# A change to a kernel

A Trainium2 kernel in Tile. Each change is traced through the code before it is run; then its result is given, and at the end why.

## The inputs

The reference program's inputs, by name, type and shape:

~~~text
x: float32 [1250, 512]
src: int32 [21250]
dst: int32 [21250]
edge_attr_64: float32 [21250, 64]
L0_gnn_Wq: float32 [512, 2048]
L0_gnn_bq: float32 [2048]
L0_gnn_Wk: float32 [512, 2048]
L0_gnn_bk: float32 [2048]
L0_gnn_Wv: float32 [512, 2048]
L0_gnn_bv: float32 [2048]
L0_gnn_Wskip: float32 [512, 2048]
L0_gnn_bskip: float32 [2048]
L0_gnn_Wlin: float32 [2048, 512]
L0_gnn_blin: float32 [512]
L0_gnn_gamma: float32 [512]
L0_gnn_beta: float32 [512]
L0_ffn_gate_w: float32 [4, 512]
L0_ffn_thr_w: float32 [1, 512]
L0_ffn_fc1_w: float32 [4, 512, 512]
L0_ffn_lora_A: float32 [4, 512, 16]
L0_ffn_lora_B: float32 [4, 16, 512]
L0_ffn_fc2_w: float32 [4, 512, 512]
L1_gnn_u: float32 [1, 16]
L1_gnn_W1: float32 [576, 1024]
L1_gnn_b1: float32 [1024]
L1_gnn_W2: float32 [1024, 512]
L1_gnn_b2: float32 [512]
L1_ffn_Wq: float32 [512, 512]
L1_ffn_bq: float32 [512]
L1_ffn_Wk: float32 [512, 512]
L1_ffn_bk: float32 [512]
L1_ffn_Wv: float32 [512, 512]
L1_ffn_bv: float32 [512]
L1_ffn_Wo: float32 [512, 512]
L1_ffn_bo: float32 [512]
L1_ffn_g1: float32 [512]
L1_ffn_beta1: float32 [512]
L1_ffn_g2: float32 [512]
L1_ffn_beta2: float32 [512]
L1_ffn_Wg: float32 [512, 8]
L1_ffn_bg: float32 [8]
L1_ffn_W1: float32 [8, 512, 256]
L1_ffn_b1: float32 [8, 256]
L1_ffn_W2: float32 [8, 256, 512]
L1_ffn_b2: float32 [8, 512]
~~~

## The kernel

This version passes the check below. Parts that the changes do not touch are left out, as marked.

~~~python
import math
from contextlib import ExitStack
import concourse.bass as bass
import concourse.tile as tile
from concourse import mybir
from concourse._compat import with_exitstack
from concourse.bass import ds
from concourse.masks import make_identity
F32 = mybir.dt.float32
F16 = mybir.dt.float16
I32 = mybir.dt.int32
AF = mybir.ActivationFunctionType
OP = mybir.AluOpType
AX = mybir.AxisListType
PSUM = bass.MemoryType.PSUM
DRAM = bass.MemoryType.DRAM
P = 128
N = 1250
D = 512
NB = 10
NP = NB * P
# ... lines 22 to 25 left out
WR = 16
NW = NP // WR
WC = 3
# ... lines 29 to 31 left out
NG = NW // 2
# ... lines 33 to 35 left out
BIG = 1e30
EPS = 1e-5
SA = 4.0
SW = 32.0
SP = 4096.0
# ... lines 41 to 46 left out
def body(ctx: ExitStack, tc: tile.TileContext, A, out, dbg=None):
# ... lines 48 to 51 left out
    dram = ctx.enter_context(tc.tile_pool(name="dram", bufs=1, space=DRAM))
    psum_es = ctx.enter_context(ExitStack())
    psum = psum_es.enter_context(tc.tile_pool(name="psum", bufs=2, space=PSUM))
    small = ctx.enter_context(tc.tile_pool(name="small", bufs=4))
    def bank(tag, name):
        return psum.tile([P, 512], F32, name=name, tag=tag, bufs=2)
    def split(hi, lo, src, scale):
        first = nc.scalar.activation(hi, src, AF.Copy, scale=float(scale))
        nc.vector.scalar_tensor_tensor(lo, src, float(scale), hi, op0=OP.mult, op1=OP.subtract)
        return first
# ... lines 62 to 68 left out
    def split_bias(hi, lo, src, bias):
        nc.scalar.activation(hi, src, AF.Identity, bias=bias)
        nc.vector.scalar_tensor_tensor(lo, src, bias, hi, op0=OP.add, op1=OP.subtract)
    def split_relu(hi, lo, src):
        nc.scalar.activation(hi, src, AF.Relu)
        nc.vector.scalar_tensor_tensor(lo, src, 0.0, hi, op0=OP.max, op1=OP.subtract)
    def mm3(ps, lh, ll, rh, rl, start, stop):
        nc.tensor.matmul(ps, lh, rh, start=start, stop=False)
        nc.tensor.matmul(ps, lh, rl, start=False, stop=False)
        nc.tensor.matmul(ps, ll, rh, start=False, stop=stop)
    minus_half = consts.tile([P, 1], F32)
    nc.vector.memset(minus_half, -0.5)
    def ln_stats(src, eps, tag, n=P):
        st = small.tile([P, 6], F32, name="st", tag=tag + "st")
        nc.vector.bn_stats(st[:n], src)
        mv = small.tile([P, 2], F32, name="mv", tag=tag + "mv")
        nc.vector.bn_aggr(mv[:n], st[:n])
        ve = small.tile([P, 1], F32, name="ve", tag=tag + "ve")
        nc.vector.tensor_scalar(ve[:n], mv[:n, 1:2], float(eps), None, op0=OP.add)
        rs = small.tile([P, 1], F32, name="rs", tag=tag + "rs")
        nc.gpsimd.tensor_tensor(rs[:n], ve[:n], minus_half[:n], op=OP.pow)
        return mv[:n, 0:1], rs[:n]
    def layernorm(dst, src, eps, tag, n=P):
        mu, rs = ln_stats(src, eps, tag, n)
        nc.vector.tensor_scalar(dst, src, mu, rs, op0=OP.subtract, op1=OP.mult)
    def norm_affine(dst, src, gamma, add, eps, tag, n=P, tmp=None):
        mu, rs = ln_stats(src, eps, tag, n)
        tmp = dst if tmp is None else tmp
        nc.vector.scalar_tensor_tensor(tmp, src, mu, gamma, op0=OP.subtract, op1=OP.mult)
        nc.vector.scalar_tensor_tensor(dst, tmp, rs, add, op0=OP.mult, op1=OP.add)
# ... lines 99 to 234 left out
    def fold(x, s, es):
# ... lines 236 to 239 left out
        tmp = wes.enter_context(tc.tile_pool(name="ftmp", bufs=1, side="right"))
        fes = wes.enter_context(ExitStack())
        one = fes.enter_context(tc.tile_pool(name="f1", bufs=1))
        two = fes.enter_context(tc.tile_pool(name="f2", bufs=2))
        man = wes.enter_context(ExitStack())
        man.enter_context(tc.manual_schedule())
        loaded, pieces = [], []
        live = Ctx()
        live.n = 0
# ... lines 249 to 258 left out
        def piece():
            assert not full()
            w, r, k, n, eye = loaded.pop(0)
            if w.t is None:
                w.t = spl.tile([P, 2, 4, D], F16, name="wspl", tag="spl")
                live.n += 1
            if eye:
                for q in range(n):
                    c = k + q
                    nc.vector.tensor_tensor(r[:, q, c * P:(c + 1) * P], r[:, q, c * P:(c + 1) * P], ident, op=OP.add)
            split(w.t[:, 0, k:k + n], w.t[:, 1, k:k + n], r[:, :n], SW)
            w.done = k + n
            ahead()
# ... lines 272 to 284 left out
        def columns():
# ... lines 286 to 291 left out
            bb = one.tile([P, 4, 4], F32, name="bb")
# ... lines 293 to 325 left out
        def norm_rows(b):
# ... lines 327 to 331 left out
            if b > 0:
                yr = two.tile([P, 2, D], F16, name="yr", bufs=3)
# ... lines 334 to 356 left out
        def alone(b):
# ... lines 358 to 362 left out
            nc.vector.scalar_tensor_tensor(ut, pr[:, :4], 1.0 / (SA * SW * math.sqrt(D)), x.cst, op0=OP.mult, op1=OP.add)
# ... lines 364 to 369 left out
        def rows(wl, h, brow):
            pb = bank("S", "pbr")
# ... lines 372 to 383 left out
        for k in range(4):
            for w, n in zip(qk[0], ("wqT", "wkT")):
                pieces.append((w, A[n], 0, k, 1, False))
# ... lines 387 to 396 left out
        next(ew)
# ... lines 398 to 401 left out
        def st():
            norm_stats(next(stats))
        def nr():
            norm_rows(next(norms))
        def ed():
            next(ew)
        def wi():
            next(wins)
# ... lines 410 to 413 left out
        for c, beside in enumerate(((st,), (ed, st), (columns,), (piece,))):
# ... lines 415 to 419 left out
        run(piece)
        for i in range(4):
            split(G[0][:, 0, i], G[0][:, 1, i], pgs[i], 1.0 / SW)
        vecs(*qk[0], 0)
        retire(*qk[0])
        beside = {1: ((piece, st), (piece, st), (piece, st), (piece, st), (st, st, st, norm_scales)),
                  2: ((wi, piece), (norm_shifts, piece, nr), (piece, nr, wi), (piece, nr), (nr, nr, ed)),
                  3: ((piece, nr), (piece, nr), (piece, nr), (piece, nr), (nr, nr, lora))}
        run(piece, piece, ed, wi, st)
# ... lines 429 to 453 left out
        split(cf[:, 0], cf[:, 1], pc[:64], 1.0 / SW)
# ... lines 455 to 460 left out
        nc.vector.tensor_scalar(brow, brow, SA * SW, None, op0=OP.mult)
        blocks = iter(range(NB))
        def more():
            if len(loaded) and not full():
                piece()
            b = next(blocks, None)
# ... lines 467 to 473 left out
        for q in range(4):
            s.tnext(q)
            piece()
        psk = [bank(t, "psk") for t in ("t", "t", "z", "z")]
        for h in range(4):
# ... lines 479 to 481 left out
            if h == 1:
                for g in range(2):
                    s.turn(g)
# ... lines 485 to 498 left out
        for i in range(4):
            split(x.sk[:, 0, i], x.sk[:, 1, i], psk[i], 1.0 / SW)
        split(x.brs[:, 0], x.brs[:, 1], brow, 1.0)
        wes.close()
    def counts(tmp, b, gsrc):
        cn = tmp.tile([P, 1], F32, name="cn")
        nc.vector.tensor_scalar(cn, gsrc[:, 2 * EA:], 1.0, None, op0=OP.max)
        nc.vector.reciprocal(cn, cn)
# ... lines 507 to 510 left out
        bb = slice(b * P, (b + 1) * P)
        nc.vector.tensor_tensor(gsrc[:, :EA], gsrc[:, :EA], gsrc[:, EA:2 * EA], op=OP.add)
        gh = tmp.tile([P, P], F16, name="gh")
        nc.scalar.activation(gh[:, :EA], gsrc[:, :EA], AF.Copy, scale=cn)
        nc.vector.scalar_tensor_tensor(gh[:, EA:], gsrc[:, :EA], cn, gh[:, :EA], op0=OP.mult, op1=OP.subtract)
        nc.sync.dma_start(ghd[bb, :], gh)
# ... lines 517 to 533 left out
    EPA = EPS * (SA * SW) ** 2
    def sparse(es, x):
# ... lines 536 to 539 left out
        U = one.tile([P, NG], F32, name="U")
# ... lines 541 to 545 left out
        TT = [one.tile([P, 2, 4, 8, WR, 4], F16, name="TT0")]
        xts = s.xts = [one.tile([P, 8, P], F16, name=f"xts{i}") for i in range(3)]
        XG = []
# ... lines 549 to 565 left out
        def load_u():
            uv = ud.rearrange("(g w d) h -> w (d h) g", w=2, d=WR)
            for w in range(2):
                nc.sync.dma_start(U[w * 64:w * 64 + 64], uv[w])
        def load_dst(b, slot=None):
# ... lines 571 to 579 left out
        def turn(g):
            nc.sync.dma_start_transpose(XT[g % 2].rearrange("p w c k e -> p (w c k) e"), XG[g % 4][:WP].rearrange("p w c n -> p (w c n)"))
        def tnext(q):
# ... lines 583 to 592 left out
            for m in range(4):
                h, j = divmod(4 * k + m, 4)
                src = ps[:, m * P:(m + 1) * P].rearrange("p (w d) -> p w d", d=WR)
                split_bias(t[:, 0, j, :, :, h], t[:, 1, j, :, :, h], src, TB[:, h, j:j + 1])
        def soft(g):
            t = TT[g // 4 % 2]
            ps = bank("S", "pS")
# ... lines 600 to 606 left out
            nc.vector.tensor_scalar(pe, DB[g % 2], rid[:, g:g + 1], -BIG, op0=OP.not_equal, op1=OP.mult)
            mx = small.tile([P, 1], F32, name="mx")
            nc.vector.tensor_tensor_reduce(pe, ps[:, :WE], pe, op0=OP.add, op1=OP.max, scale=1.0, scalar=-BIG, accum_out=mx)
            nm = small.tile([P, 1], F32, name="nm")
            nc.vector.tensor_scalar(nm, mx, -SC, 1e20, op0=OP.mult, op1=OP.min)
            eb = small.tile([P, 1], F32, name="eb")
            uu = U[:, g:g + 1]
            nc.vector.tensor_scalar(eb, nm, uu, uu, op0=OP.subtract, op1=OP.add)
            den = small.tile([P, 1], F32, name="den")
            nc.scalar.activation(pe, pe, AF.Exp, bias=eb, scale=SC, accum_out=den)
            rc = small.tile([P, 1], F32, name="rc")
            nc.vector.tensor_scalar(den, den, 1e-30, 1.0 / SP, op0=OP.max, op1=OP.mult)
            nc.vector.reciprocal(rc, den)
            p2 = ph
            pv = pe.rearrange("p (c e) -> p c e", c=WC)
            nc.scalar.activation(p2[:, 0, :, :WP], pv, AF.Copy, scale=rc)
            nc.vector.scalar_tensor_tensor(p2[:, 1, :, :WP], pv, rc, p2[:, 0, :, :WP], op0=OP.mult, op1=OP.subtract)
        def turn_p(g):
            nc.sync.dma_start_transpose(PTT[g % 2].rearrange("p a c n -> p (a c) n"), ph.rearrange("p a c n -> p (a c n)"))
        def loop():
            with ExitStack() as es:
                one = es.enter_context(tc.tile_pool(name="l1", bufs=1))
                two = es.enter_context(tc.tile_pool(name="l2", bufs=2))
                es.enter_context(tc.manual_schedule())
                XG.append(one.tile([P, 2, WC, 2 * D], F16, name="xg3"))
                TT.append(one.tile([P, 2, 4, 8, WR, 4], F16, name="TT1"))
# ... lines 633 to 635 left out
                def zgroup(g):
                    pt = PTT[g % 2]
                    ps = bank("z", "pz")
                    for c in range(WC):
                        for a, k in ((0, 0), (0, 1), (1, 0)):
                            for w in range(2):
                                ww = slice(w * 64, w * 64 + 64)
# ... lines 643 to 645 left out
                    split(ZR[g][:, 0], ZR[g][:, 1], ps, 1.0 / SP)
                def turn_z(g):
                    nc.sync.dma_start_transpose(ZT[g // 4 % 2][:, :, g % 4], ZR.pop(g).rearrange("p a n -> p (a n)"))
# ... lines 649 to 653 left out
                def outpart(b, h):
# ... lines 655 to 660 left out
                    if h == 3:
                        biases(ps, GT.pop(b), x.brs)
                        nc.gpsimd.tensor_tensor(FIN[b], FIN[b], bet, op=OP.add)
                def last(b):
                    ps, OUT[b] = PO.pop(b), FIN.pop(b)
                    norm_affine(OUT[b], ps, gam, OUT[b], EPA, "a", tmp=ps)
                def put(b):
                    nc.sync.dma_start(xad[b * P:(b + 1) * P, :], OUT.pop(b))
# ... lines 669 to 672 left out
                at = one.tile([P, AC, 2 * EA + 1], F16, name="at")
                nc.vector.memset(at[:, :, 2 * EA:], 1.0)
                WI, WA, RV, GT, OD = {}, {}, {}, {}, {}
                def attr_load(q):
# ... lines 677 to 680 left out
                    if k == 0:
                        RV[b] = nc.sync.value_load(x.sta[0:1, b:b + 1], min_val=0, max_val=E - w * P)
                        WI[b] = two.tile([P, AWIN[0]], I32, name="wi")
# ... lines 684 to 688 left out
                def attr_prep(q):
# ... lines 690 to 694 left out
                    if k == 0:
                        wf = two.tile([P, AWIN[0]], F32, name="wf")
                        nc.vector.tensor_scalar(wf[:, :w], WI[b][:, :w], float(-b * P), None, op0=OP.add)
                        WI[b] = wf
                    split(at[:, :n, :EA], at[:, :n, EA:2 * EA], WA[q][:, :n], SA)
# ... lines 700 to 702 left out
                def attrs(q):
# ... lines 704 to 707 left out
                    pg = bank("z", "pG")
                    for c in range(n):
                        nc.tensor.matmul(pg[:, :2 * EA + 1], OD[q][:, c], at[:, c], start=c == 0, stop=c == n - 1)
                    if k == 0:
                        GT[b] = one.tile([P, 2 * EA + 1], F32, name="gt")
                        nc.vector.tensor_copy(GT[b], pg[:, :2 * EA + 1])
                    else:
                        nc.vector.tensor_tensor(GT[b], GT[b], pg[:, :2 * EA + 1], op=OP.add)
# ... lines 716 to 721 left out
                for g in range(4 * NB + 6):
# ... lines 723 to 729 left out
                    if g + 2 < NG:
                        turn(g + 2)
# ... lines 732 to 742 left out
                    if k == 1 and 0 < b <= NB:
                        GT[b - 1] = turn_sel(two, GT[b - 1])
# ... lines 745 to 757 left out
        s.turn, s.tnext, s.soft, s.turn_p, s.loop = turn, tnext, soft, turn_p, loop
        return s
    def dense(x):
        with ExitStack() as es:
# ... lines 762 to 771 left out
            for b in range(NB):
# ... lines 773 to 775 left out
                def chunk(e0, k):
# ... lines 777 to 784 left out
                    split(at[:k, :EA], at[:k, EA:2 * EA], ca[:k], SA)
# ... lines 786 to 792 left out
                    for o, n in NSL:
                        ps = bank("S", "pF")
# ... lines 795 to 805 left out
                nc.vector.tensor_scalar(z, acc[:, :N], 0.0, -BIG, op0=OP.is_equal, op1=OP.mult)
                nc.scalar.activation(lt, acc[:, :N], AF.Ln, bias=tiny)
                nc.vector.scalar_tensor_tensor(lt, lt, 1.0 / SC, z, op0=OP.mult, op1=OP.add)
                nc.sync.dma_start(Ls[b * P:(b + 1) * P], lt)
                nc.sync.dma_start(Gs[b * P:(b + 1) * P], acc[:, N:])
        with ExitStack() as es:
            one = es.enter_context(tc.tile_pool(name="q1", bufs=1))
            two = es.enter_context(tc.tile_pool(name="q2", bufs=2))
            U = one.tile([P, NB, 4], F32, name="qU")
            nc.sync.dma_start(U, ud.rearrange("(b p) h -> p b h", p=P))
# ... lines 816 to 823 left out
            for h in range(4):
                for b in range(NB):
                    bb = slice(b * P, (b + 1) * P)
                    t = two.tile([P, 2, 4, P], F16, name="qT")
                    for j in range(4):
                        ps = bank("t", "qpT")
                        for c in range(4):
                            mm3(ps[:, :P], x.G[h][:, 0, c, j * P:(j + 1) * P], x.G[h][:, 1, c, j * P:(j + 1) * P],
                                xh[:, c, bb], xl[:, c, bb], c == 0, c == 3)
                        split_bias(t[:, 0, j], t[:, 1, j], ps[:, :P], x.TB[:, h, j:j + 1])
                    L = one.tile([P, N], F32, name="qL")
                    nc.sync.dma_start(L, Ls[bb])
                    m3 = small.tile([P, 3], F32, name="m3")
                    for k, (n0, n) in enumerate(NSL):
                        ps = bank("S", "qpS")
                        for j in range(4):
                            mm3(ps[:, :n], t[:, 0, j], t[:, 1, j], xh[:, j, n0:n0 + n], xl[:, j, n0:n0 + n], j == 0, j == 3)
                        nc.vector.tensor_tensor_reduce(L[:, n0:n0 + n], ps[:, :n], L[:, n0:n0 + n], op0=OP.add, op1=OP.max,
                                                       scale=1.0, scalar=-BIG, accum_out=m3[:, k:k + 1])
# ... lines 843 to 845 left out
                    nc.vector.tensor_scalar(nm, mx, -SC, 1e20, op0=OP.mult, op1=OP.min)
                    eb = small.tile([P, 1], F32, name="eb")
                    uu = U[:, b, h:h + 1]
                    nc.vector.tensor_scalar(eb, nm, uu, uu, op0=OP.subtract, op1=OP.add)
                    den = small.tile([P, 1], F32, name="den")
                    nc.scalar.activation(L, L, AF.Exp, bias=eb, scale=SC, accum_out=den)
                    rc = small.tile([P, 1], F32, name="rc")
                    nc.vector.tensor_scalar(den, den, 1e-30, 1.0 / SP, op0=OP.max, op1=OP.mult)
                    nc.vector.reciprocal(rc, den)
                    nc.scalar.activation(ph[:, 0, :N], L, AF.Copy, scale=rc)
                    nc.vector.scalar_tensor_tensor(ph[:, 1, :N], L, rc, ph[:, 0, :N], op0=OP.mult, op1=OP.subtract)
# ... lines 857 to 860 left out
                    for i in range(4):
                        xc = two.tile([P, NB, 2, P], F16, name="qxc")
# ... lines 863 to 868 left out
                        split(zt[:, 0, i], zt[:, 1, i], ps[:, :P], 1.0 / SP)
                    ps = bank("fo", "qpo")
                    for i in range(4):
                        if h == 0:
                            mm3(ps, xh[:, i, bb], xl[:, i, bb], x.sk[:, 0, i], x.sk[:, 1, i], i == 0, False)
                        mm3(ps, zt[:, 0, i], zt[:, 1, i], x.W[h][:, 0, i], x.W[h][:, 1, i], h > 0 and i == 0, i == 3 and h < 3)
                    acc = two.tile([P, D], F32, name="qacc")
                    if h > 0:
                        nc.sync.dma_start(acc, skd[bb, :])
                    if h == 3:
                        gt = two.tile([P, 2 * EA + 1], F32, name="qgt")
                        nc.sync.dma_start(gt, Gs[bb])
                        biases(ps, turn_sel(two, counts(two, b, gt)), x.brs)
                    if h == 0:
                        nc.scalar.activation(acc, ps, AF.Copy)
                    else:
                        nc.vector.tensor_tensor(acc, acc, ps, op=OP.add)
                    if h < 3:
                        nc.sync.dma_start(skd[bb, :], acc)
                    else:
                        xi = load_x(two, b, "qx")
                        nc.vector.tensor_tensor(xi, xi, bet, op=OP.add)
                        norm_affine(acc, acc, gam, xi, EPA, "a")
                        nc.sync.dma_start(xad[bb, :], acc)
# ... lines 893 to 896 left out
    late = ctx.enter_context(tc.tile_pool(name="late", bufs=1, side="right"))
# ... lines 898 to 900 left out
    yT = late.tile([P, 2, 4, NP], F16)
# ... lines 902 to 917 left out
    x4d = dram.tile([NP, D], F32, name="x4d")
    xcd = dram.tile([NP, D], F32, name="xcd")
    yd = dram.tile([NP, D], F32, name="yd")
    ymd = dram.tile([MT * P, D], F32, name="ymd")
    def load_w(pool, raws, name, src, nk, width, scale=SW, t=None, tag="rw"):
# ... lines 923 to 925 left out
        for k0 in range(0, nk, step):
# ... lines 927 to 930 left out
            if width > 512:
                for n0 in range(0, width, 512):
                    split(t[:, 0, k0, n0:n0 + 512], t[:, 1, k0, n0:n0 + 512], rr[:, 0, n0:n0 + 512], scale)
            else:
                w = 512 // width
                for k in range(k0, k1, w):
                    split(t[:, 0, k:k + w], t[:, 1, k:k + w], rr[:, k - k0:k - k0 + w], scale)
# ... lines 938 to 946 left out
    def rows2(pool, o, src, scale):
        q, n = o.shape[1], o.shape[2]
        r = pool.tile([q, n], F32, name="r2f", tag=f"r2f{q}_{n}")
        nc.sync.dma_start(r, src.rearrange("(q n) -> q n", n=n) if len(src.shape) == 1 else src)
        t = pool.tile([q, 2, n], F16, name="r2h", tag=f"r2h{q}_{n}")
        split(t[:, 0], t[:, 1], r, scale)
        for k in range(2):
            nc.sync.dma_start(o[k:k + 1], t[:, k])
    def norm_T(b, pool):
        y = pool.tile([P, D], F32, name="yn")
        layernorm(y, xs[:, b], EPS, "n")
        yr = pool.tile([P, 2, D], F16, name="yr")
        split(yr[:, 0], yr[:, 1], y, SA)
        nc.sync.dma_start_transpose(yT[:, :, :, b * P:(b + 1) * P].rearrange("p a k n -> p (a k) n"), yr.rearrange("p a n -> p (a n)"))
        return y
    def stage_b(es, raws, f1):
        one = es.enter_context(tc.tile_pool(name="b1", bufs=1))
        two = es.enter_context(tc.tile_pool(name="b2", bufs=2))
        sm = es.enter_context(tc.tile_pool(name="bsm", bufs=4))
# ... lines 966 to 968 left out
        split(gws[:, 0], gws[:, 1], gw, SW)
# ... lines 970 to 972 left out
        for e in range(4):
            split(las[:, e, :, 0], las[:, e, :, 1], la[:, e], SW)
        cf = one.tile([P, 2, D], F16, name="cf")
        nc.sync.dma_start(cf, cfd)
        norm_T(0, two)
        norm_T(1, two)
        for e in range(4):
            load_w(one, raws, "f1", A["fc1T"][e], 4, D, t=f1[e])
        def gate(b):
            bb = slice(b * P, (b + 1) * P)
            pg = bank("S", "pgt")
            for k in range(4):
                mm3(pg[:, :5], yT[:, 0, k, bb], yT[:, 1, k, bb], gws[:, 0, k], gws[:, 1, k], k == 0, k == 3)
            isc = 1.0 / (SA * SW)
            lg = sm.tile([P, 8], F32, name="lg")
            nc.vector.tensor_scalar(lg[:, :5], pg[:, :5], isc, None, op0=OP.mult)
            mx = sm.tile([P, 1], F32, name="gmx")
            nc.vector.tensor_reduce(mx, lg[:, :4], axis=AX.X, op=OP.max)
            nc.vector.tensor_scalar(lg[:, :4], lg[:, :4], mx, None, op0=OP.subtract)
            nc.vector.tensor_scalar(lg[:, 4:5], lg[:, 4:5], -1.0, 80.0, op0=OP.mult, op1=OP.min)
            ex = sm.tile([P, 8], F32, name="gex")
            nc.scalar.activation(ex[:, :5], lg[:, :5], AF.Exp)
            rr = sm.tile([P, 2], F32, name="grr")
            nc.vector.tensor_reduce(rr[:, 0:1], ex[:, :4], axis=AX.X, op=OP.add)
            nc.vector.tensor_scalar(rr[:, 1:2], ex[:, 4:5], 1.0, 4.0, op0=OP.add, op1=OP.mult)
            nc.vector.reciprocal(rr, rr)
            w = sm.tile([P, 4], F32, name="gw4")
            nc.vector.tensor_scalar(w, ex[:, :4], rr[:, 0:1], rr[:, 1:2], op0=OP.mult, op1=OP.subtract)
            nc.vector.tensor_scalar(w, w, 0.0, None, op0=OP.max)
            ws = sm.tile([P, 2], F32, name="gws2")
            nc.vector.tensor_reduce(ws[:, 0:1], w, axis=AX.X, op=OP.add)
            nc.vector.tensor_scalar(ws[:, 1:2], ws[:, 0:1], 0.0, None, op0=OP.is_equal)
            nc.vector.tensor_tensor(ws[:, 0:1], ws[:, 0:1], ws[:, 1:2], op=OP.add)
            nc.vector.reciprocal(ws[:, 0:1], ws[:, 0:1])
            nc.vector.tensor_scalar(w, w, ws[:, 0:1], 1.0 / (SA * SW * SW), op0=OP.mult, op1=OP.mult)
            return w
        for s in range(5):
            n0 = s * 256
            w2 = [gate(2 * s), gate(2 * s + 1)]
            for b in (2 * s + 2, 2 * s + 3):
                if b < NB:
                    norm_T(b, two)
            pls = [bank("z", "pl") for _ in range(2)]
            for e in range(4):
                hd = two.tile([P, 2, 4, 256], F16, name="hd")
                for m2 in range(2):
                    ps = bank("t", "ph")
                    for q in range(2):
                        m = 2 * m2 + q
                        for k in range(4):
                            mm3(ps[:, q * 256:(q + 1) * 256], f1[e][:, 0, k, m * P:(m + 1) * P], f1[e][:, 1, k, m * P:(m + 1) * P],
                                yT[:, 0, k, n0:n0 + 256], yT[:, 1, k, n0:n0 + 256], k == 0, k == 3)
                    split_relu(hd[:, 0, 2 * m2:2 * m2 + 2], hd[:, 1, 2 * m2:2 * m2 + 2], ps.rearrange("p (q n) -> p q n", q=2))
                for o in range(2):
                    oo = slice(o * P, (o + 1) * P)
# ... lines 1028 to 1033 left out
            for o in range(2):
                b = 2 * s + o
                pl = pls[o][:, :P].rearrange("p (e a r) -> p e a r", e=4, a=2)
                l1 = sm.tile([P, 4, 2, 16], F32, name="l1")
                nc.scalar.activation(l1, pl, AF.Copy)
                l2 = sm.tile([P, 4, 16], F32, name="l2")
                nc.vector.tensor_tensor(l2, l1[:, :, 0], l1[:, :, 1], op=OP.add)
                nc.vector.tensor_tensor(l2, l2, w2[o][:, :, None].to_broadcast([P, 4, 16]), op=OP.mult)
                l2f = l2.rearrange("p e r -> p (e r)")
                lh = sm.tile([P, P], F16, name="lh")
                split(lh[:, :64], lh[:, 64:], l2f, SA)
                pt = psum.tile([P, P], F16, name="ptl", tag="S")
                nc.tensor.transpose(pt, lh, ident)
                lT = sm.tile([P, P], F16, name="lT")
# ... lines 1048 to 1051 left out
                nc.vector.scalar_tensor_tensor(xs[:, b], po, 1.0 / (SA * SW), xs[:, b], op0=OP.mult, op1=OP.add)
    def stage_c(es, raws, b2):
        one = es.enter_context(tc.tile_pool(name="c1", bufs=1, side="right"))
        two = es.enter_context(tc.tile_pool(name="c2", bufs=2, side="right"))
# ... lines 1056 to 1067 left out
        nc.scalar.activation(wa, wr, AF.Copy, scale=SW)
        nc.vector.scalar_tensor_tensor(wbf[:EA], wr[:EA], SW, wa[:EA], op0=OP.mult, op1=OP.subtract)
        rows2(one, wb[EA:EA + 2], A["L1_gnn_b1"], SA * SW)
        w2 = load_w(one, raws, "w2", A["L1_gnn_W2"], 8, D)
        yield
        def prep(b):
            if b < NB:
                y = norm_T(b, two)
# ... lines 1076 to 1079 left out
        for s in range(5):
            n0 = s * 256
            prep(2 * s + 2)
            prep(2 * s + 3)
            h = two.tile([P, 2, 8, 256], F16, name="hc")
            for m2 in range(4):
                ps = bank("t", "phc")
                for q in range(2):
                    m = 2 * m2 + q
                    mm = slice(m * P, (m + 1) * P)
                    pq = ps[:, q * 256:(q + 1) * 256]
                    for k in range(4):
                        mm3(pq, w1[:, 0, k, mm], w1[:, 1, k, mm],
                            yT[:, 0, k, n0:n0 + 256], yT[:, 1, k, n0:n0 + 256], k == 0, False)
                    nc.tensor.matmul(pq, wa[:, mm], aggT[:, n0:n0 + 256], start=False, stop=False)
                    nc.tensor.matmul(pq, wb[:, m], agg2[:, n0:n0 + 256], start=False, stop=True)
                split_relu(h[:, 0, 2 * m2:2 * m2 + 2], h[:, 1, 2 * m2:2 * m2 + 2], ps.rearrange("p (q n) -> p q n", q=2))
            for o in range(2):
                b = 2 * s + o
                oo = slice(o * P, (o + 1) * P)
# ... lines 1100 to 1102 left out
                nc.vector.scalar_tensor_tensor(xs[:, b], po, 1.0 / (SA * SW * SW), xs[:, b], op0=OP.mult, op1=OP.add)
                nc.sync.dma_start(xcd[b * P:(b + 1) * P, :], xs[:, b])
                nc.sync.dma_start(yd[b * P:(b + 1) * P, :], norm_T(b, two))
    def attn_weights(pool, raws, ctxT):
        wv = load_w(None, raws, "Wv", A["L1_ffn_Wv"], 4, D, t=ctxT[:, :, :, :D])
        wqk = []
        for n in ("Wq", "Wk"):
            wqk.append(load_w(pool, raws, n, A["L1_ffn_" + n], 4, D))
        bv = pool.tile([2, 1, D], F16, name="bv")
        rows2(pool, bv, A["L1_ffn_bv"], SA * SW)
        rows2(pool, bo, A["L1_ffn_bo"], SA * SW)
        return wqk, wv, bv
    def attention(dl, weights, bqk, vhl, ctxT):
        wqk, wv, bv = weights
        with ExitStack() as es:
            qk = es.enter_context(tc.tile_pool(name="atqk", bufs=2, side="right"))
            big = es.enter_context(tc.tile_pool(name="atbig", bufs=5, side="right"))
            at = es.enter_context(tc.tile_pool(name="at1", bufs=1, side="right"))
            sm = es.enter_context(tc.tile_pool(name="dsm", bufs=4, side="right"))
            ps3 = es.enter_context(tc.tile_pool(name="psd", bufs=2, space=PSUM))
            es.enter_context(tc.manual_schedule())
            ph = [at.tile([P, 2, NP], F16, name=f"dph{i}") for i in range(4)]
            for t in ph:
                nc.gpsimd.memset(t[:, :, N:], 0.0)
            PTD = [[at.tile([P, 2, NB, 256], F16, name=f"ptd{e}{i}") for i in range(2)] for e in range(2)]
            KS = ((0, 512), (512, 512), (1024, N - 1024))
            HV = [slice(0, 64), slice(64, P)]
            scale = 0.125 / (SA * SW) ** 2
            units = [(hp, b) for hp in range(4) for b in range(NB)]
            NU = len(units)
            QN, KN, QS, KH, ST, PJ = {}, {}, {}, {}, {}, {}
            LG, PE, MN, DEN, RC, AV = {}, {}, {}, {}, {}, {}
            def piece(hp, v, s):
                if s == 0:
                    if v == 0:
                        QN[hp] = qk.tile([P, NP], F16, name="qn")
                        QS[hp] = qk.tile([P, 2, NP], F16, name="qs")
                        ST[hp, v] = qk.tile([P, NP], F16, name="ql", bufs=1)
                    else:
                        KN[hp] = qk.tile([P, NP], F16, name="kn")
                        KH[hp] = qk.tile([P, 2, NP], F16, name="kh2")
                        ST[hp, v] = qk.tile([P, NP], F16, name="kh", bufs=1)
                nn = slice(s * 256, s * 256 + 256)
                mm = slice(hp * P, (hp + 1) * P)
# ... lines 1147 to 1157 stand in the diff
                        for k in range(2):
                            if v == 0:
                                nc.sync.dma_start(QS[hp][HV[k], e], (QN[hp], st)[k][HV[e]])
                            else:
                                nc.sync.dma_start(KH[hp][HV[k], e], st[HV[e]])
            def value(b):
                bb = slice(b * P, (b + 1) * P)
                ps = AV[b] = ps3.tile([P, D], F32, name="pv", tag="m")
                for k in range(4):
                    mm3(ps, yT[:, 0, k, bb], yT[:, 1, k, bb], wv[:, 0, k], wv[:, 1, k], k == 0, False)
                nc.tensor.matmul(ps, ones2, bv[:, 0], start=False, stop=True)
            def value_split(b):
                split(vhl[:, b, :, 0], vhl[:, b, :, 1], AV.pop(b).rearrange("p (h d) -> p h d", h=8), 1.0 / SW)
            def logits(t, e):
                if t >= NU:
                    return
                hp, b = units[t]
                bb = slice(b * P, (b + 1) * P)
                ps = LG[t, e] = ps3.tile([P, 3 * D], F32, name="pS", tag="S")
                for n0, n in KS:
                    nc.tensor.matmul(ps[:, n0:n0 + n], QS[hp][:, e, bb], KH[hp][:, e, n0:n0 + n], start=True, stop=False)
                if e == 1:
                    for n0, n in KS:
                        for i in range(2):
                            nc.tensor.matmul(LG[t, i][:, n0:n0 + n], QN[hp][HV[i], bb], KN[hp][HV[i], n0:n0 + n], start=False, stop=True)
            def evac(t, e):
                if t >= NU:
                    return
                if e == 0:
                    MN[t] = sm.tile([P, 2], F32, name="dmn")
                pe = PE[t, e] = big.tile([P, N], F32, name="pe", tag="pe")
                nc.vector.tensor_scalar(pe, LG.pop((t, e))[:, :N], -scale, None, op0=OP.mult, op1=OP.min, accum_out=MN[t][:, e:e + 1])
            def expo(t, e):
                if t >= NU:
                    return
                if e == 0:
# ... lines 1194 to 1205 stand in the diff
                pe, p2 = PE[t, e], ph[t % 2 * 2 + e]
                nc.scalar.activation(p2[:, 0, :N] if direct(t, e) else pe, pe, AF.Copy, scale=RC[t][:, e:e + 1])
            def low(t, e):
                pe, p2 = PE.pop((t, e)), ph[t % 2 * 2 + e]
                if direct(t, e):
                    nc.vector.scalar_tensor_tensor(p2[:, 1, :N], pe, RC[t][:, e:e + 1], p2[:, 0, :N], op0=OP.mult, op1=OP.subtract)
                else:
                    nc.vector.tensor_copy(p2[:, 0, :N], pe)
                    nc.gpsimd.tensor_tensor(p2[:, 1, :N], pe, p2[:, 0, :N], op=OP.subtract)
            def turn(t, e):
                if t < 0:
                    return
                o = t % 2
                nc.sync.dma_start_transpose(PTD[e][t // 2 % 2][:, :, :, o * P:(o + 1) * P].rearrange("p a c n -> p (a c) n"),
                                            ph[t % 2 * 2 + e].rearrange("p a n -> p (a n)"))
            def av(p, half):
                if half == 0:
                    AV[p] = ps3.tile([P, D], F32, name="pav", tag="m")
                ps, hp = AV[p], p // 5
                for c in range(5 * half, 5 * half + 5):
                    n = rows_of(c)
                    for a, k in ((0, 0), (0, 1), (1, 0)):
# ... lines 1228 to 1246 stand in the diff
            vals = iter(range(4, NB))
            for e in range(2):
                logits(0, e)
            for e in range(2):
# ... lines 1251 to 1323 stand in the diff
        sm = es.enter_context(tc.tile_pool(name="aosm", bufs=4))
        wo = one.tile([P, 2, 4, D], F16, name="wo")
        for k in range(2):
# ... lines 1327 to 1347 stand in the diff
            pg = ps3.tile([P, D], F32, name="pgl", tag="m")
            for k in range(4):
                mm3(pg[:, :8], yT[:, 0, k, bb], yT[:, 1, k, bb], wgs[:, 0, k], wgs[:, 1, k], k == 0, k == 3)
            lg = sm.tile([P, 8], F32, name="mlg")
            nc.vector.scalar_tensor_tensor(lg, pg[:, :8], 1.0 / (SA * SW), bg, op0=OP.mult, op1=OP.add)
            m8 = sm.tile([P, 8], F32, name="m8")
            nc.vector.max(m8, lg)
            i8 = sm.tile([P, 8], mybir.dt.uint32, name="i8")
            nc.vector.max_index(i8, m8, lg)
# ... lines 1357 to 1363 stand in the diff
            w1 = wp.tile([P, 8, 2, 4, 256], F16, name="mw1")
            w2 = wp.tile([P, 8, 2, 2, D], F16, name="mw2")
            for e in range(8):
                nc.scalar.dma_start(w1[:, e].rearrange("p a k n -> p (a k n)"), m1d[e])
            for e in range(8):
                nc.scalar.dma_start(w2[:, e].rearrange("p a k n -> p (a k n)"), m2d[e])
            mo = es.enter_context(tc.tile_pool(name="mo1", bufs=1, reuse_waits="tile"))
            two = es.enter_context(tc.tile_pool(name="mo2", bufs=2, reuse_waits="tile"))
            pm = es.enter_context(tc.tile_pool(name="psm", bufs=2, space=PSUM))
            ones = mo.tile([P, P], F16, name="ones")
            nc.vector.memset(ones, 1.0)
            lower = mo.tile([P, P], F16, name="lower")
            nc.vector.memset(lower, -1.0)
            nc.gpsimd.affine_select(out=lower, in_=lower, pattern=[[-1, P]], compare_op=OP.is_ge, fill=0.0,
                                    base=0, channel_multiplier=1)
            ioi = mo.tile([P, 2, P], I32, name="ioi")
            nc.gpsimd.iota(ioi[:, 0], pattern=[[1, P]], base=0, channel_multiplier=0)
            nc.gpsimd.iota(ioi[:, 1], pattern=[[P, P]], base=0, channel_multiplier=1)
            io = mo.tile([P, P], F16, name="io")
            nc.vector.tensor_copy(io, ioi[:, 0])
            tof = mo.tile([P, MT], F32, name="tof")
            nc.vector.tensor_scalar(tof, ioi[:, 0, :MT], float(P), None, op0=OP.mult)
            tok = mo.tile([P, NB], F16, name="tok")
            nc.vector.memset(tok, 0.0)
            for b in range(NB):
                n = rows_of(b)
                nc.vector.tensor_copy(tok[:n, b:b + 1], ioi[:n, 1, b:b + 1])
            pR = pm.tile([P, D], F32, name="pR", tag="y")
            for b in range(NB):
                nc.tensor.matmul(pR[:, 8 * b:8 * NB + 8].rearrange("p (b e) -> p b e", e=8), ones,
# ... lines 1394 to 1404 left out
            nc.vector.tensor_scalar(off, sc[:, 3, 7:], float(P), None, op0=OP.mult)
            sm8 = mo.tile([P, NB, 8], F32, name="sm8")
            nc.vector.tensor_tensor(sm8, pR[:, :8 * NB].rearrange("p (b e) -> p b e", e=8), off[:, None, :8].to_broadcast([P, NB, 8]), op=OP.add)
            nc.vector.tensor_tensor(sm8, sm8, OH, op=OP.mult)
# ... lines 1409 to 1411 left out
            nc.vector.tensor_tensor(srel, slf[:, None, :].to_broadcast([P, MT, NB]), tof[:, :, None].to_broadcast([P, MT, NB]), op=OP.subtract)
            slot = mo.tile([P, NB], I32, name="slot")
# ... lines 1414 to 1423 left out
            rows2(mo, b2r, A["L1_ffn_b2"], SA * SW)
# ... lines 1425 to 1429 left out
            def fetch(t):
                pk = pm.tile([P, D], F32, name="pk", tag="k")
                oh = two.tile([P, NB, P], F16, name="oh")
# ... lines 1433 to 1435 left out
                ix = two.tile([P, 1], I32, name="ix", bufs=4)
                nc.vector.tensor_copy(ix, pk[:, 0:1])
                xg = two.tile([P, 2 * D], F16, name="xmg", bufs=3)
                nc.gpsimd.indirect_dma_start(out=xg, out_offset=None, in_=x4r[:, :],
                                             in_offset=bass.IndirectOffsetOnAxis(ap=ix, axis=0))
                XT[t] = two.tile([P, 8, P], F16, name="xmt", bufs=3)
                nc.sync.dma_start_transpose(XT[t], xg)
                ev = nc.vector.value_load(ei[0:1, t:t + 1], min_val=0, max_val=7)
                wt = two.tile([P, 2, 2048], F16, name="wmt")
# ... lines 1445 to 1447 left out
            def tile_(t):
# ... lines 1449 to 1454 left out
                hf = two.tile([P, 2, P], F32, name="hf")
                hh = two.tile([P, 2, 2, P], F16, name="hh")
                for m in range(2):
                    for k in range(4):
                        mm = slice(m * P, (m + 1) * P)
                        mm3(ps[:, m * P:(m + 1) * P], v1[:, 0, k, mm], v1[:, 1, k, mm], xt[:, k], xt[:, 4 + k], k == 0, k == 3)
                    nc.scalar.activation(hf[:, m], ps[:, m * P:(m + 1) * P], AF.Gelu, bias=b1[:, ds(ea, 1), m], scale=1.0 / (SA * SW))
                split(hh[:, 0], hh[:, 1], hf, SA)
# ... lines 1463 to 1466 left out
                y = two.tile([P, D], F32, name="ym")
                nc.scalar.activation(y, py, AF.Copy, scale=1.0 / (SA * SW))
# ... lines 1469 to 1477 left out
            nc.scalar.dma_start(x4, x4d.rearrange("(b p) n -> p b n", p=P))
            for b in range(NB):
                n = rows_of(b)
                yg = two.tile([P, D], F32, name="yg", bufs=4)
                nc.gpsimd.indirect_dma_start(out=yg[:n], out_offset=None, in_=ymd[:, :],
                                             in_offset=bass.IndirectOffsetOnAxis(ap=slot[:n, b:b + 1], axis=0))
                t = two.tile([P, D], F32, name="mt", bufs=4)
                nc.gpsimd.tensor_tensor(t[:n], yg[:n], x4[:n, b], op=OP.add)
                norm_affine(t[:n], t[:n], g2[:n], xs[:n, b], EPS, "n", n)
# ... lines 1487 to 1492 left out
    def advance(gen):
        next(gen, None)
# ... lines 1495 to 1500 left out
    split(wgs[:, 0], wgs[:, 1], wg, SW)
# ... lines 1502 to 1505 left out
    bqk = late.tile([P, 2, 4], F32)
    nc.sync.dma_start(bqk, A["bqkcols"])
    nc.scalar.activation(bqk, bqk, AF.Copy, scale=SA * SW)
# ... lines 1509 to 1524 left out
    vp = vs.enter_context(tc.tile_pool(name="dvhl", bufs=1))
    vhl = vp.tile([P, NB, 8, 2, 64], F16, name="vhl")
    ctxT = vp.tile([P, 2, 4, NP], F16, name="ctxT")
    dl = ExitStack()
    weights = attn_weights(dl.enter_context(tc.tile_pool(name="dwqk", bufs=1)), raws, ctxT)
# ... lines 1530 to 1539 left out
    attention(dl, weights, bqk, vhl, ctxT)
    vs.close()
    if "x4" in dbg:
        for b in range(NB):
            nc.sync.dma_start(dbg["x4"][b * P:(b + 1) * P], x4d[b * P:(b + 1) * P, :])
# ... lines 1545 to 1582 left out
~~~

## The check

Each version is built for the chip and then run in the instruction-level simulator with its race detector on. The run must end, and the outputs must be finite and agree with the reference within bounds. A version can fail by a data race, a semaphore race, a deadlock, NaN or inf, wrong values, a read of memory that it has not written, or a refusal by the build. The simulator fills memory that was never written with NaN and refuses most reads of bytes that still belong to an earlier tile. Tile gives a tile its slot at its first write; tiles of one tag take their slots in the order in which the code first writes them, while other ready work may be reordered; a deadlock over slots is found when the kernel is built. The race detector takes semaphore waits and drains, with what follows from them, as order. Queue order serves between TensorE's matmuls and transposes, except in the row-tile case below; on another engine it does not order a compute instruction's write after an earlier compute instruction's read, whatever the distance. It also counts as data races, when nothing orders them, two engines on one PSUM bank and 32-partition quadrant, reads included; two matmuls from different row tiles of one tiling mode into one bank and quadrant; and two Pool instructions in which different Q7 cores both read or both write the same 16 partitions, the cores being counted from each operand's start partition. A wait on an engine's compute instruction covers its earlier compute instructions. Most reads of SBUF or PSUM bytes last written under another tensor's name are refused, padding included.

## Change 1, to the kernel above

~~~diff
--- before.py
+++ after.py
@@ -1147,11 +1147,14 @@
                 ps = PJ[hp, v, s] = ps3.tile([P, D], F32, name="pq", tag="m")
                 for k in range(4):
                     mm3(ps[:, :256], wqk[v][:, 0, k, mm], wqk[v][:, 1, k, mm], yT[:, 0, k, nn], yT[:, 1, k, nn], k == 0, k == 3)
-            def piece_split(hp, v, s):
+            def piece_hi(hp, v, s):
                 nn = slice(s * 256, s * 256 + 256)
-                ps = PJ.pop((hp, v, s))
+                hi = QN[hp] if v == 0 else ST[hp, v]
+                nc.scalar.activation(hi[:, nn], PJ[hp, v, s][:, :256], AF.Identity, bias=bqk[:, v, hp:hp + 1])
+            def piece_lo(hp, v, s):
+                nn = slice(s * 256, s * 256 + 256)
                 hi, lo = (QN[hp], ST[hp, v]) if v == 0 else (ST[hp, v], KN[hp])
-                split_bias(hi[:, nn], lo[:, nn], ps[:, :256], bqk[:, v, hp:hp + 1])
+                nc.vector.scalar_tensor_tensor(lo[:, nn], PJ.pop((hp, v, s))[:, :256], bqk[:, v, hp:hp + 1], hi[:, nn], op0=OP.add, op1=OP.subtract)
                 if s == 4:
                     st = ST.pop((hp, v))
                     for e in range(2):
@@ -1194,12 +1197,14 @@
                     DEN[t] = sm.tile([P, 2], F32, name="dden")
                 pe = PE[t, e]
                 nc.scalar.activation(pe, pe, AF.Exp, bias=MN[t][:, e:e + 1], scale=-1.0, accum_out=DEN[t][:, e:e + 1])
-            def recip(t):
+            def recip(t, e):
                 if t >= NU:
                     return
-                RC[t] = sm.tile([P, 2], F32, name="drc")
-                nc.vector.tensor_scalar(DEN[t], DEN[t], 1.0 / SP, None, op0=OP.mult)
-                nc.vector.reciprocal(RC[t], DEN[t])
+                if e == 0:
+                    RC[t] = sm.tile([P, 2], F32, name="drc")
+                d, r = DEN[t][:, e:e + 1], RC[t][:, e:e + 1]
+                nc.vector.tensor_scalar(d, d, 1.0 / SP, None, op0=OP.mult)
+                nc.vector.reciprocal(r, d)
             def direct(t, e):
                 return t >= NU - 1 or (e == 0 and t % 2 == 0)
             def norm(t, e):
@@ -1228,19 +1233,23 @@
                         for e in range(2):
                             nc.tensor.matmul(ps[HV[e], :256], vhl[:n, c, 2 * hp + e, a], PTD[e][p % 2][:n, k, c],
                                              start=c == 0 and a == 0 and k == 0, stop=c == NB - 1 and a == 1)
-            def av_split(p):
+            def av_hi(p):
                 hp, n0 = p // 5, p % 5 * 256
-                split(ctxT[:, 0, hp, n0:n0 + 256], ctxT[:, 1, hp, n0:n0 + 256], AV.pop(p)[:, :256], 1.0 / SP)
-            for s in range(4):
-                for v in range(2):
-                    piece(0, v, s)
-                    piece_split(0, v, s)
+                nc.scalar.activation(ctxT[:, 0, hp, n0:n0 + 256], AV[p][:, :256], AF.Copy, scale=1.0 / SP)
+            def av_lo(p):
+                hp, n0 = p // 5, p % 5 * 256
+                nc.vector.scalar_tensor_tensor(ctxT[:, 1, hp, n0:n0 + 256], AV.pop(p)[:, :256], 1.0 / SP, ctxT[:, 0, hp, n0:n0 + 256],
+                                               op0=OP.mult, op1=OP.subtract)
+            def pieces_now(*qs):
+                for q in qs:
+                    piece(*q)
+                    piece_hi(*q)
+                    piece_lo(*q)
+            pieces_now(*[(0, v, s) for s in range(4) for v in range(2)])
             for b in range(2):
                 value(b)
                 value_split(b)
-            for v in range(2):
-                piece(0, v, 4)
-                piece_split(0, v, 4)
+            pieces_now(*[(0, v, 4) for v in range(2)])
             for b in range(2, 4):
                 value(b)
                 value_split(b)
@@ -1251,73 +1260,87 @@
                 evac(0, e)
                 expo(0, e)
                 logits(1, e)
-            recip(0)
+            for e in range(2):
+                recip(0, e)
             todo = iter([(hp, v, s) for hp in range(1, 4) for v in range(2) for s in range(5)])
             count = {3: 2, 4: 3, 5: 2, 6: 3}
             for u in (9, 19):
                 count.update({u: 1, u + 1: 1, u + 2: 1, u + 3: 2, u + 4: 1, u + 5: 2, u + 6: 1, u + 7: 1})
-            late_split = []
+            his, los = [], []
+            def split_hi():
+                while his:
+                    f, g, q = his.pop(0)
+                    f(*q)
+                    los.append((g, q))
+            def split_lo():
+                while los:
+                    g, q = los.pop(0)
+                    g(*q)
             fin = None
-            fins = []
-            def pieces():
-                n = count.get(t, 0)
-                if n:
-                    count[t] = n - 1
-                    if len(late_split) == 1:
-                        splits()
-                    q = next(todo)
-                    piece(*q)
-                    late_split.append(q)
-            def splits():
-                while late_split:
-                    piece_split(*late_split.pop(0))
+            plan = {}
+            for b in range(8):
+                t0 = 35 + b
+                for k, dt in (("mm", 0), ("u", 1), ("y", 2), ("gate", 4)):
+                    plan.setdefault(t0 + dt, []).append((k, b))
             for t in range(NU + 4):
                 odd = t % 2
                 p1, p2 = (t - 3) // 2, (t - 4) // 2
                 if t == 28:
-                    splits()
+                    split_hi()
+                    split_lo()
                     dl.close()
-                    fin, gate = attn_out(es, ctxT, ps3)
+                    fin = attn_out(es, ctxT, ps3)
                 if not odd and 0 <= p2 < 20:
                     av(p2, 1)
-                if odd:
-                    pieces()
+                    his.append((av_hi, av_lo, (p2,)))
                 if t < NU:
                     norm(t, 0)
                 evac(t + 1, 0)
                 expo(t + 1, 0)
+                split_lo()
                 logits(t + 2, 0)
+                if odd and count.get(t, 0):
+                    q = next(todo)
+                    piece(*q)
+                    his.append((piece_hi, piece_lo, q))
+                    count[t] -= 1
                 if t < NU:
                     norm(t, 1)
                 evac(t + 1, 1)
-                splits()
-                if not odd and 0 <= p2 < 20:
-                    av_split(p2)
-                    if p2 >= 15:
-                        fins += [2 * (p2 - 15), 2 * (p2 - 15) + 1]
+                recip(t + 1, 0)
                 expo(t + 1, 1)
+                split_hi()
                 logits(t + 2, 1)
-                turn(t - 1, 1) if t <= NU else None
+                if t <= NU:
+                    turn(t - 1, 1)
                 for e in range(2):
                     if t < NU:
                         low(t, e)
-                recip(t + 1)
+                recip(t + 1, 1)
                 if t < NU:
                     turn(t, 0)
+                for k, b in plan.get(t, ()):
+                    fin[k](b)
                 if odd and 0 <= p1 < 20:
                     av(p1, 0)
-                while count.get(t, 0):
-                    pieces()
+                for _ in range(count.get(t, 0)):
+                    if t < 7 or _:
+                        split_hi()
+                        split_lo()
+                    q = next(todo)
+                    piece(*q)
+                    his.append((piece_hi, piece_lo, q))
                 if t < 3:
                     for b in (next(vals), next(vals)):
                         value(b)
                         value_split(b)
-                if fins and t >= 35:
-                    fin(fins.pop(0))
-            for b in fins:
-                fin(b)
-            for b in range(NB):
-                gate(b)
+            split_hi()
+            split_lo()
+            for b in (8, 9):
+                fin["mm"](b)
+            for k in ("u", "y", "gate"):
+                for b in (8, 9):
+                    fin[k](b)
     def attn_out(es, ctxT, ps3):
         two = es.enter_context(tc.tile_pool(name="ao2", bufs=2))
         one = es.enter_context(tc.tile_pool(name="ao1", bufs=1))
@@ -1327,21 +1350,29 @@
             nc.scalar.dma_start(wo[:, :, 2 * k:2 * k + 2].rearrange("p a k n -> p a (k n)"), wod[:, k])
         g1 = row_bcast(one, "g1", A["L1_ffn_g1"], D)
         be1 = row_bcast(one, "be1", A["L1_ffn_beta1"], D)
-        def fin(b):
+        U, PW = {}, {}
+        def fin_mm(b):
             bb = slice(b * P, (b + 1) * P)
-            u = two.tile([P, D], F32, name="u")
-            nc.sync.dma_start(u, yd[bb, :])
-            ps = ps3.tile([P, D], F32, name="pwo", tag="m")
+            U[b] = two.tile([P, D], F32, name="u")
+            nc.sync.dma_start(U[b], yd[bb, :])
+            ps = PW[b] = ps3.tile([P, D], F32, name="pwo", tag="m")
             for k in range(4):
                 mm3(ps, ctxT[:, 0, k, bb], ctxT[:, 1, k, bb], wo[:, 0, k], wo[:, 1, k], k == 0, False)
             nc.tensor.matmul(ps, ones2, bo[:, 0], start=False, stop=True)
-            nc.vector.scalar_tensor_tensor(u, ps, 1.0 / (SA * SW), u, op0=OP.mult, op1=OP.add)
-            norm_affine(u, u, g1, be1, EPS, "n")
-            nc.sync.dma_start(x4d[bb, :], u)
+        def fin_u(b):
+            u = U[b]
+            nc.vector.scalar_tensor_tensor(u, PW.pop(b), 1.0 / (SA * SW), u, op0=OP.mult, op1=OP.add)
+            U[b] = u, ln_stats(u, EPS, "n")
+        def fin_y(b):
+            bb = slice(b * P, (b + 1) * P)
+            u, (mu, rs) = U.pop(b)
+            nc.vector.scalar_tensor_tensor(u, u, mu, g1, op0=OP.subtract, op1=OP.mult)
+            nc.vector.scalar_tensor_tensor(u, u, rs, be1, op0=OP.mult, op1=OP.add)
             yr = two.tile([P, 2, D], F16, name="yr")
             split(yr[:, 0], yr[:, 1], u, SA)
+            nc.sync.dma_start_transpose(yT[:, :, :, bb].rearrange("p a k n -> p (a k) n"), yr.rearrange("p a n -> p (a n)"))
             nc.sync.dma_start(x4r[bb, :], yr.rearrange("p a n -> p (a n)"))
-            nc.sync.dma_start_transpose(yT[:, :, :, bb].rearrange("p a k n -> p (a k) n"), yr.rearrange("p a n -> p (a n)"))
+            nc.sync.dma_start(x4d[bb, :], u)
         def gate(b):
             bb = slice(b * P, (b + 1) * P)
             n = rows_of(b)
@@ -1357,7 +1388,7 @@
             i8f = sm.tile([P, 1], F32, name="i8f")
             nc.vector.tensor_copy(i8f, i8[:, 0:1])
             nc.vector.tensor_scalar(OH[:n, b], io8[:n], i8f[:n], None, op0=OP.is_equal)
-        return fin, gate
+        return {"mm": fin_mm, "u": fin_u, "y": fin_y, "gate": gate}
     def moe():
         with ExitStack() as es:
             wp = es.enter_context(tc.tile_pool(name="mow", bufs=1, side="right", reuse_waits="tile"))
~~~

### Trace

1. Hunks in diff order.
 - `piece_split` becomes `piece_hi` (ScalarE) and `piece_lo` (VectorE). Both read the `pq` tile, ps3 tag "m".
 - `recip(t, e)` now works on one column of `DEN`/`RC`.
 - `av_split` becomes `av_hi` and `av_lo`, which read `pav`, tag "m". `pieces_now` serves the start.
 - The main loop gets queues `his`/`los` and a `plan` of `mm`, `u`, `y`, `gate` at t0 = 35 + b plus 0, 1, 2, 4. The tail handles blocks 8 and 9.
 - `attn_out` returns four functions. `fin_mm` holds `pwo` (tag "m") until `fin_u`, and `U[b]` lives until `fin_y`. `gate` uses `pgl`, tag "m".

2. Can `recip(t+1, 0)` run before its data exists? `expo(t+1, 0)` writes `DEN[t+1][:, 0:1]` earlier in the same trip. The later `expo(t+1, 1)` writes column 1, which is disjoint. `RC` is created at e == 0 and column 1 is filled before the next trip's `norm(t+1, 1)`. `recip(0, e)` stands after both `expo(0, e)`. At t = 39, t + 1 = NU returns early. Closed by `d, r = DEN[t][:, e:e + 1], RC[t][:, e:e + 1]`.

3. Two readers in one PSUM bank: `piece_hi` on ScalarE and `piece_lo` on VectorE. The lo instruction takes `hi[:, nn]` as an operand, which the hi instruction writes, so data order separates them. The same holds for `av_lo`, which reads `ctxT[:, 0, ...]`. Each has one PSUM tensor input and an fp16 SBUF output, which is legal.

4. Does head 1 finish in time? Trips 3 to 6 make 2+3+2+3 = 10 pieces, q0 to q9. q9 is made at t = 6, its hi runs at t = 7, and its lo runs at t = 8 in `split_lo()`, directly before `logits(10, 0)`, the first unit of head 1. q19 is likewise split low at t = 18, before `logits(20, 0)`. q29 is split by the t = 28 branch before `dl.close()`. The data are ready.

5. Slots of tag "m": bufs=2. Trip 5 starts with q4 in `his`. Its `split_lo()` finds `los` empty, q5 becomes the second live tile, `split_hi()` moves both to `los`, and `av(1, 0)` asks for a third. Is this a cycle? The release comes from lo(q4) on VectorE, in the `range(1)` loop below. VectorE reaches it through `low(5, e)` and `recip(6, 1)`, none of which needs the blocked TensorE work. Trip 11 is alike: q11, q12 and `av(4, 0)`. The lo comes at t = 12 after `evac(13, 0)`, whose logits were issued at t = 11 before `av(4, 0)`. With engine order kept, TensorE only stalls. No cycle here, though three tiles are asked of two slots.

6. The same question at the end of the loop. The plan list for one trip is filled by increasing b, so the trip-40 list is gate(1), y(3), u(4), mm(5).
 - t = 39: `split_lo()` frees AV17. gate(0) takes and frees `pgl`, u(3) frees PW[3], mm(4) takes PW[4], and `av(18, 0)` takes AV18. Two live.
 - t = 40: `av(18, 1)` runs, `split_lo()` has nothing, and `split_hi()` only moves av18 to `los`. Still live: PW[4] and AV18.
 - gate(1) then writes `pg = ps3.tile([P, D], F32, name="pgl", tag="m")`, a third tile.

7. What can free a slot for gate(1)? PW[4] is freed by `fin_u(4)`, a VectorE instruction that stands after gate(1) in the list. AV18 is freed by `av_lo(18)` on VectorE at t = 41. Ahead of both in VectorE's code order stands gate(1)'s own `nc.vector.scalar_tensor_tensor(lg, pg[:, :8], ...)`, which needs the matmul that waits for the slot. So `lg` waits for the matmul, the matmul for a slot, and the slot for a VectorE instruction behind `lg`. `es.enter_context(tc.manual_schedule())` governs this code. If it keeps each engine's order, the cycle is closed. The Trainium skill calls the VectorE queue strict FIFO, so the hardware would not step past it either. Only a scheduler that moves u(4) ahead of `lg` escapes.

8. Does the plan run to its end? NB = 10, so NU = 40 and the loop `for t in range(NU + 4)` ends at t = 43. For b = 7, mm is at 42, u at 43, y at 44 and gate at 46. Gates 5 and 6 are at 44 and 45. The tail runs only `(8, 9)`. So fin_y(7), gate(5), gate(6) and gate(7) never run.

9. What does this leave? Rows 896 to 1023 of `x4d` and `x4r` get no write from the printed code, and `OH[:, 5:8]` is not set by a gate. `moe` reads all of `x4d` in `nc.scalar.dma_start(x4, x4d.rearrange(...))` and multiplies by `OH` in `sm8`. Whether `OH` is filled beforehand stands in lines left out. The `x4d` read alone gives never-written rows, which the simulator fills with NaN.

10. Remaining places. `U` has two slots: at trip 37 y(0) precedes mm(2) in the list, so the third tile follows the last use of the first. ctxT for block 0 has its lo at t = 35, before the plan's mm(0). Block 7 has AV18's lo at t = 41 and mm(7) at 42. The last trip frees AV19 (lo at t = 43) and PW[7] (u at 43), so mm(8) and mm(9) fit two slots. These hold.

11. Weighing. Two faults stand. The missing y(7) and gates are certain in the printed code but show only when the simulator reaches `moe`. The slot cycle at t = 40 would come first, because the build finds it. It rests on manual scheduling keeping VectorE's written order. The forecast is a deadlock over tag "m" at build. If the scheduler can reorder past it, NaN or an unwritten read follows from the missing block.

Verdict before the run: it deadlocks (chance of passing: 3 in 100).

### Result

The version deadlocked.

~~~text
DeadlockException: Deadlock detected!
Tile pgl_29369 (needed by I-29370, InstMatmult from kernel.py::76) is waiting for a slot of tag 'm' of pool 'psd' (bufs=2); all of that tag's slots are held by pav_29306, pwo_29292.
If the tiles on a line above must be live at the same time, raise bufs= for their tag or give some of them another tag.
  line 1610, in kernel: with _tile.TileContext(nc) as tc:
~~~

## Trying a fix

Steps 6 and 7 found it: `pgl_29369` is likely gate(1)'s tile at t = 40; `pav_29306` matches AV18 and `pwo_29292` PW[4]. The repair must put `u` before `gate`, with `mm` last. Step 8's dropped `y` and gates need the plan run to its end.

~~~diff
--- before.py
+++ after.py
@@ -1279,8 +1279,7 @@
             fin = None
             plan = {}
-            for b in range(8):
-                t0 = 35 + b
-                for k, dt in (("mm", 0), ("u", 1), ("y", 2), ("gate", 4)):
-                    plan.setdefault(t0 + dt, []).append((k, b))
+            for k, dt in (("y", 2), ("u", 1), ("gate", 4), ("mm", 0)):
+                for b in range(NB):
+                    plan.setdefault(35 + b + dt, []).append((k, b))
             for t in range(NU + 4):
                 odd = t % 2
@@ -1337,8 +1336,6 @@
             split_hi()
             split_lo()
-            for b in (8, 9):
-                fin["mm"](b)
-            for k in ("u", "y", "gate"):
-                for b in (8, 9):
+            for t in range(NU + 4, NU + 9):
+                for k, b in plan[t]:
                     fin[k](b)
     def attn_out(es, ctxT, ps3):
~~~

Each trip now runs y, u, gate, mm. An even trip holds one AV tile, and u frees PW before gate and then mm take the other slot. `U` keeps two slots because y(b-2) precedes mm(b). AV19's lo at t = 43 precedes mm(8); the drain reaches gate(9) at t = 48. The remaining risk is a race or value fault that the build failure hid, perhaps in left-out lines; it looks small. Chance of passing: 87 in 100.

The patched version passed the check.

The run confirms the two hunks together, in the simulator and not on a chip; the drain hunk was not tested alone. The patch cures the fault, keeping the hi and lo split. It gives up `gate` ahead of `y` and `u` within a trip, and the separate tail for blocks 8 and 9. "The repair must put `u` before `gate`" is too strong: `split_lo()` before the plan would by count also free a slot, untested.

## Why change 1 failed

A tile waits until a slot of its tag is free, as the message says, so the work that frees the slot must not stand behind the waiting tile's own reader on one engine when that engine's order is kept.

Before the change, `gate` was safe with tag "m": all gates ran after the last `fin`, and each `fin` consumed its own `pwo`.

On a chip. The build stops while the instructions are being ordered, so no program exists and nothing reaches a chip.

The trace in hindsight. The forecast was right, and by the right cause. Steps 6 and 7 decided it. Step 7 left open whether manual scheduling keeps the written order; the result settles that nothing escaped the cycle. Its "Only a scheduler that moves u(4) ahead of `lg` escapes" is too narrow: `av_lo(18)` moved ahead of `lg` would by count free a slot as well. Step 5's stalls close no cycle, as it held: the patched version leaves trips 5 and 11 unchanged and builds.

The second fault, steps 8 and 9, recounts correctly from the loop's end at trip 43. Its effect was not run, and step 9 leaves `OH`'s initial contents to left-out lines. The patched version does not have it: it plans all `NB` blocks and runs the rest over `range(NU + 4, NU + 9)`.

To carry over. When a change splits a tile's producer and consumer across trips of a software pipeline, list the live tiles of each tag at every new request. Where all slots are held, check that the work freeing at least one of them does not wait, through data or an engine's kept order, on the requester's own work. Check also that the loop reaches the last trip of the plan.
